# A change to a kernel

A Trainium2 kernel in raw Bass. Each change is traced through the code before it is run; then its result is given, and at the end why.

## The inputs

From the reference program:

~~~python
kernel_name = 'mk_perceiver_d1_seqx_r2_a5fb83'
~~~

The reference program's inputs, by name, type and shape:

~~~text
x: float32 [1, 256, 1024]
ctx_2048: float32 [1, 25088, 1024]
mask_BxS2_bk0: bool [1, 25088]
L0_attn_Wqa: float32 [1024, 256]
L0_attn_Wqb: float32 [256, 3072]
L0_attn_Wkva: float32 [1024, 320]
L0_attn_Wkvb: float32 [256, 4096]
L0_attn_Wout: float32 [2048, 1024]
L0_ffn_gate_w: float32 [1024, 8]
L0_ffn_w1: float32 [8, 1024, 4096]
L0_ffn_b1: float32 [8, 4096]
L0_ffn_w2: float32 [8, 4096, 1024]
L0_ffn_b2: float32 [8, 1024]
L0_ffn_wd: float32 [8, 1024, 32]
L0_ffn_wu: float32 [8, 32, 1024]
L0_ffn_sw1: float32 [1024, 4096]
L0_ffn_sb1: float32 [4096]
L0_ffn_sw2: float32 [4096, 1024]
L0_ffn_sb2: float32 [1024]
L0_ffn_swd: float32 [1024, 32]
L0_ffn_swu: float32 [32, 1024]
~~~

## The kernel

This version passes the check below. Parts that the changes do not touch are left out, as marked.

~~~python
from contextlib import ExitStack
import concourse.bass as bass
from concourse import mybir
F32 = mybir.dt.float32
F32R = mybir.dt.float32r
BF16 = mybir.dt.bfloat16
I32 = mybir.dt.int32
U32 = mybir.dt.uint32
U8 = mybir.dt.uint8
ALU = mybir.AluOpType
ACT = mybir.ActivationFunctionType
X = mybir.AxisListType.X
P = 128
D = 1024
TOK = 256
NT = TOK // P
NC = D // P
HALF = 512
KEYS = 25088
NBLK = KEYS // HALF
KJ = HALF // P
NLIST = 56
H = 16
NOPE = 128
ROPE = 64
QH = NOPE + ROPE
RANK = 256
NR = RANK // P
E = 8
TOPK = 2
CAP = int(TOK * 1.25 / E)
SLOTS = TOPK * CAP
F = 4096
NF = F // P
AR = 32
TILE = 4096
HT = TILE // 2
STEPS = F // HALF
RAW = 6
SPLIT = 3
ROUND = [("s1", 0), ("w1", 0)] + [x for k in range(1, STEPS) for x in (("w1", k), ("w2", k - 1))]\
    + [("s2", 0), ("w2", STEPS - 1)]
NHALF = 2 * len(ROUND)
assert NHALF % RAW == 0 and NHALF % SPLIT == 0
FIRST_HALF = {tile: 2 * n for n, tile in enumerate(ROUND)}
COMBINE = 9
COMB_BANKS = (4, 3, 7, 2)
TURN = 3
S_BANKS = (5, 6, 7, 0)
NEG = -1e30
SCALE = QH ** -0.5
EPS = 1e-5
C_ID, C_UP, C_CAUS = 0, 128, 256
C_COS, C_SIN = 384, 448
C_I8, C_I40, C_BNO = 512, 520, 560
NCONST = 560 + NBLK
def build(nc, x, ctx, mask, Wqa, Wqb, Wkva, Wkvb, Wout, gate_w, w1, b1, w2, b2, wd, wu,
          sw1, sb1, sw2, sb2, swd, swu, consts, out):
    with ExitStack() as stack:
        def sb(name, shape, dt=F32):
            return stack.enter_context(nc.sbuf_tensor(name, shape, dt))
        def sem(name):
            return stack.enter_context(nc.semaphore(name))
        x_sb = sb("x_sb", [P, NT, D])
# ... lines 65 to 91 left out
        slot_w = sb("slot_w", [SLOTS, E])
        slot_w_e = sb("slot_w_e", [SLOTS, 1])
# ... lines 94 to 123 left out
        def sb_early(name, shape, dt=F32):
            return early.enter_context(nc.sbuf_tensor(name, shape, dt))
# ... lines 126 to 128 left out
        h = projecting.enter_context(nc.sbuf_tensor("h", [P, 2 * NT * D], F32))
        hN = h[:, 0:NT * D].rearrange("p (t d) -> p t d", t=NT)
        hT = h[:, NT * D:2 * NT * D].rearrange("p (c t) -> p c t", c=NC)
        def part_of(memory):
            def part(at, shape, rows=P):
                n = 1
                for s in shape:
                    n *= s
                v = memory[0:rows, at:at + n]
                if len(shape) == 2:
                    return v.rearrange("p (a b) -> p a b", a=shape[0])
                if len(shape) == 3:
                    return v.rearrange("p (a b c) -> p a b c", a=shape[0], b=shape[1])
                return v
            return part
        part = part_of(arena)
# ... lines 145 to 169 left out
        projecting.close()
        attn_s = [sb_early(f"attn_{n}", [P, 2, TOK], F32R) for n in ("hi", "lo")]
        wout_s = [sb_early(f"wout_{n}", [P, 2, D], F32R) for n in ("hi", "lo")]
        early.close()
        hT_s = [sb(f"hT_{n}", [P, NC, TOK], F32R) for n in ("hi", "lo")]
        w_s = [sb(f"w_{n}", [P, SPLIT, HT], F32R) for n in ("hi", "lo")]
        raw = sb("raw", [P, RAW, HT])
        sel = sb("sel", [P, NT, E * SLOTS])
        xs_s = [sb(f"xs_{n}", [P, NC, SLOTS], F32R) for n in ("hi", "lo")]
        hid_s = [sb(f"hid_{n}", [P, 2, 4, SLOTS], F32R) for n in ("hi", "lo")]
        shid_s = [sb(f"shid_{n}", [P, 4, TOK], F32R) for n in ("hi", "lo")]
        y_s = [sb(f"y_{n}", [SLOTS, 2, HALF], F32R) for n in ("hi", "lo")]
        ct_e = sb("ct_e", [SLOTS, TOK], F32R)
        late = sb("late", [P, 8464])
        late_part = part_of(late)
        fN = late_part(0, [NT, D])
        a_sb = late_part(6992, [HALF], rows=SLOTS)
        fT = late_part(2048, [NC, TOK])
        combT = late_part(2048, [E, TOK], rows=SLOTS)
        selw = late_part(4096, [NT, E * SLOTS])
        shid = late_part(4096, [4, TOK])
        xs = late_part(7824, [NC, SLOTS])
        hid = late_part(7504, [4, SLOTS])
        wd_sb = late_part(5376, [NC, AR])
        wub_sb = late_part(5632, [2, HALF], rows=AR + 1)
        ga = late_part(6656, [SLOTS], rows=AR + 1)
        gs = late_part(6736, [TOK], rows=AR + 1)
        ps = stack.enter_context(nc.psum_tensor("ps", [P, 8, HALF], F32))
        consts_in, x_in, mask_in, small_in = sem("consts_in"), sem("x_in"), sem("mask_in"), sem("small_in")
        dve_chain = sem("dve_chain")
        ones_set, constb_set = sem("ones_set"), sem("constb_set")
        any_ready, any_ps, list_ready = sem("any_ready"), sem("any_ps"), sem("list_ready")
        b1_ps, b1T_ready = sem("b1_ps"), sem("b1T_ready")
        ln_var_ready = [sem(f"ln_var_ready{n}") for n in range(3)]
        ln_sd_ready = [sem(f"ln_sd_ready{n}") for n in range(3)]
        ln_h_ready = [sem(f"ln_h_ready{n}") for n in range(3)]
        lnT_ps = [sem(f"lnT_ps{n}") for n in range(3)]
# ... lines 207 to 231 left out
        wout_used = sem("wout_used")
        x2_ready = sem("x2_ready")
        gate_ps, g_neg_ready, g_exp_ready = sem("gate_ps"), sem("g_neg_ready"), sem("g_exp_ready")
        onehot_ready, pos_ps, sel_ready = sem("onehot_ready"), sem("pos_ps"), sem("sel_ready")
        combT_ps, combT_ready = sem("combT_ps"), sem("combT_ready")
        gate_in, swd_used = sem("gate_in"), sem("swd_used")
        norm_hi, norm_lo = sem("norm_hi"), sem("norm_lo")
        raw_in = [sem(f"raw_in{s}") for s in range(RAW)]
        w_hi_done, w_lo_done, w_used = sem("w_hi_done"), sem("w_lo_done"), sem("w_used")
        wd_in, wub_in = sem("wd_in"), sem("wub_in")
        gather_ps, xs_hi_done, xs_ready = sem("gather_ps"), sem("xs_hi_done"), sem("xs_ready")
        adapt_ps, ga_ready, gs_ready = sem("adapt_ps"), sem("ga_ready"), sem("gs_ready")
        a_copied, a_turned = sem("a_copied"), sem("a_turned")
        gelu_done, b1e_ready = sem("gelu_done"), sem("b1e_ready")
        hid_hi_done, hid_ready = sem("hid_hi_done"), sem("hid_ready")
        sgelu_done, shid_hi_done, shid_ready = sem("sgelu_done"), sem("shid_hi_done"), sem("shid_ready")
        slot_w_ps, y_hi_done = sem("slot_w_ps"), sem("y_hi_done")
        y_ps, y_ready, ct_ready = sem("y_ps"), sem("y_ready"), sem("ct_ready")
        comb_ps, comb_added, sh_added = sem("comb_ps"), sem("comb_added"), sem("sh_added")
        sh_ps, out_ready, out_stored = sem("sh_ps"), sem("out_ready"), sem("out_stored")
        ctx_v = ctx.rearrange("(b p j) d -> b p j d", p=P, j=KJ)
        mask_rows_v = mask.rearrange("(b n) -> b n", n=HALF)
        out_v = out.rearrange("a (t p) d -> p (a t) d", p=P)
        def half_source(e, n):
            (kind, k), x = ROUND[n // 2], n % 2
            if kind == "w1":
                return w1[bass.ds(e, 1)].rearrange("a (c p) f -> p (a c) f", p=P)[:, 4 * x:4 * x + 4, k * HALF:(k + 1) * HALF]
            if kind == "w2":
                return w2[bass.ds(e, 1)].rearrange("a (k x j p) d -> k x p (a j) d", x=2, j=2, p=P)[k, x]
            if kind == "s1":
                return sw1.rearrange("(c p) (s x f) -> s x p c f", p=P, s=STEPS, x=2)[bass.ds(e, 1), x]\
                    .rearrange("a p c f -> (a p) c f")
            return sw2.rearrange("(s x j p) d -> s x p j d", x=2, j=2, p=P)[bass.ds(e, 1), x].rearrange("a p j d -> (a p) j d")
        def half_view(v, n):
            return v.rearrange("p (c f) -> p c f", c={"w1": 4, "w2": 2, "s1": 8, "s2": 2}[ROUND[n // 2][0]])
        out_sb = late_part(4096, [NT, D])
        block = stack.enter_context(nc.Block())
        @block.sync
        def _(sp):
            sp.dma_start(mask_blocks[:, :], mask_rows_v[1:1 + NBLK, :]).then_inc(mask_in, 16)
            sp.dma_start(cst[:, :], consts).then_inc(consts_in, 16)
            sp.dma_start(x_sb[:, :, :], x.rearrange("a (t p) d -> p (a t) d", p=P)).then_inc(x_in, 16)
            sp.dma_start(b1_raw[:, 0:2, :], b1.rearrange("e (f q) -> (e f) q", q=P).rearrange("(a r) q -> r a q", r=P))\
                .then_inc(small_in, 16)
# ... lines 276 to 293 left out
            for s in range(4):
                sp.dma_start(wout_sb[:, 4 * s:4 * s + 4, :],
                             Wout[s * HALF:(s + 1) * HALF, :].rearrange("(h p) n -> p h n", p=P)).then_inc(wout_in[s], 16)
            sp.wait_ge(qk_ps, H)
            for n in range(RAW):
                sp.dma_start(half_view(raw[:, n, :], n), half_source(0, n)).then_inc(raw_in[n], 16)
            sp.wait_ge(x2_ready, NT * 2)
            sp.dma_start(wd_sb, swd.rearrange("(c p) r -> p c r", p=P)).then_inc(wd_in, 16)
            sp.dma_start(wub_sb[0:AR].rearrange("p a b -> p (a b)"), wu[0]).then_inc(wub_in, 16)
            sp.dma_start(wub_sb[AR:AR + 1].rearrange("p a b -> p (a b)"), b2[0:1, :]).then_inc(wub_in, 16)
            sp.wait_ge(adapt_ps, 1)
            sp.dma_start(wd_sb, wd[0].rearrange("(c p) r -> p c r", p=P)).then_inc(wd_in, 16)
            def load(e, n, source_e, m):
                sp.wait_ge(w_lo_done, NHALF * e + n + 1)
                sp.dma_start(half_view(raw[:, m % RAW, :], m), half_source(source_e, m)).then_inc(raw_in[m % RAW], 16)
            with sp.Fori(0, E - 1) as e:
                for n in range(NHALF):
                    if n + RAW < NHALF:
                        load(e, n, e, n + RAW)
                    else:
                        load(e, n, e + 1, n + RAW - NHALF)
                    if n == 10:
                        sp.wait_ge(adapt_ps, e + 2)
                        sp.dma_start(wd_sb, wd[bass.ds(e + 1, 1)].rearrange("a (c p) r -> p (a c) r", p=P)).then_inc(wd_in, 16)
                sp.wait_ge(y_ps, e + 2)
                sp.dma_start(wub_sb[0:AR].rearrange("p a b -> p (a b)"),
                             wu[bass.ds(e + 1, 1)].rearrange("a r d -> (a r) d")).then_inc(wub_in, 16)
                sp.dma_start(wub_sb[AR:AR + 1].rearrange("p a b -> p (a b)"), b2[bass.ds(e + 1, 1), :])\
                    .then_inc(wub_in, 16)
            for n in range(NHALF - RAW):
                load(E - 1, n, E - 1, n + RAW)
            sp.wait_ge(y_ps, E + 1)
            sp.dma_start(wub_sb[0:AR].rearrange("p a b -> p (a b)"), swu).then_inc(wub_in, 16)
            sp.dma_start(wub_sb[AR:AR + 1].rearrange("p a b -> p (a b)"), sb2.rearrange("(a d) -> a d", a=1))\
                .then_inc(wub_in, 16)
            for t in range(NT):
                for a in range(2):
                    sp.wait_ge(out_ready, 2 * t + a + 1)
                    sp.dma_start(out_v[:, t, a * HALF:(a + 1) * HALF], out_sb[:, t, a * HALF:(a + 1) * HALF])\
                        .then_inc(out_stored, 16)
            sp.wait_ge(out_stored, 16 * NT * 2)
        @block.scalar
        def _(act):
            def layernorm_sd(n):
                act.wait_ge(ln_var_ready[n], 1)
                nc.scalar.activation(ln_sd[:, :], ln_var[:, :], ACT.Sqrt).then_inc(ln_sd_ready[n], 1)
            def layernorm_drain(n, scale, hT=hT):
                for t in range(NT):
                    act.wait_ge(lnT_ps[n], 2 * t + 1)
                    nc.scalar.activation(hT[:, 0:4, t * P:(t + 1) * P], ps[:, 2 * t, :].rearrange("p (c q) -> p c q", c=4),
                                         ACT.Copy, scale=scale).then_inc(lnT_act[n], 1)
# ... lines 345 to 351 left out
            with act.Fori(0, pairs) as i:
# ... lines 353 to 356 left out
                for q in range(NT):
# ... lines 358 to 361 left out
                    act.wait_ge(t_filled[0], 10 * i + 8 + q + 1)
                    nc.scalar.activation(probT[:, q, 0:HALF], ps[:, 4, :], ACT.Copy).then_inc(t_drained[0], 1)
            layernorm_sd(1)
            layernorm_drain(1, 1.0)
            act.wait_ge(proj_ps, 1)
            nc.scalar.activation(qaT, ps[:, 4, :].rearrange("p (k t) -> p k t", k=NR), ACT.Copy).then_inc(qaT_ready, 1)
            def queries_turned(t):
                act.wait_ge(qpeT_ps, t + 1)
                nc.scalar.activation(q_peT[:, :, t * P:(t + 1) * P],
                                     ps[:, 2 * t:2 * t + 2, :].rearrange("p b (h q) -> p (b h) q", h=4), ACT.Copy)\
                    .then_inc(qpeT_ready, 1)
# ... lines 373 to 403 left out
            def gathered_hi(count):
                act.wait_ge(gather_ps, count)
                nc.scalar.activation(xs_s[0][:, :, :].rearrange("p (a c) s -> p a (c s)", a=2), ps[:, 0:2, 0:4 * SLOTS],
                                     ACT.Copy).then_inc(xs_hi_done, 1)
                nc.scalar.activation(xs.rearrange("p (a c) s -> p a (c s)", a=2), ps[:, 0:2, 0:4 * SLOTS], ACT.Copy)\
                    .then_inc(xs_hi_done, 1)
            def weigh_hi(count):
                act.wait_ge(y_ps, count)
                act.wait_ge(ct_ready, count)
                nc.scalar.activation(y_s[0][:, :, :], ps[0:SLOTS, 3:5, :], ACT.Copy, scale=slot_w_e[:, 0:1]).then_inc(y_hi_done, 1)
            def half(e, n):
                at = NHALF * e + n
                act.wait_ge(raw_in[n % RAW], 16 * (NHALF // RAW * e + n // RAW + 1))
                act.wait_ge(w_used, at + 1)
                nc.scalar.activation(w_s[0][:, n % SPLIT, :], raw[:, n % RAW, :], ACT.Copy).then_inc(w_hi_done, 1)
                if n == 3:
                    act.wait_ge(w_used, NHALF * e + 2 + SPLIT)
                    act.wait_ge(b1e_ready, e + 1)
                    for j in range(4):
                        last = nc.scalar.activation(shid[:, j, :], ps[:, 5 + j // 2, (j % 2) * TOK:(j % 2 + 1) * TOK],
                                                    ACT.Gelu, bias=b1_e[:, NF + j:NF + j + 1])
                    last.then_inc(sgelu_done, 1)
                if n == 4:
                    act.wait_ge(adapt_ps, e + 2)
                    nc.scalar.activation(ga[0:AR, :], ps[0:AR, 7, 0:SLOTS], ACT.Gelu).then_inc(ga_ready, 1)
                if n == 5:
                    act.wait_ge(sgelu_done, e + 1)
                    nc.scalar.activation(shid_s[0][:, :, :], shid, ACT.Copy).then_inc(shid_hi_done, 1)
                for k in range(STEPS):
                    first = FIRST_HALF["w1", k]
                    if n == first + 3:
                        act.wait_ge(w_used, NHALF * e + first + 2 + SPLIT)
                        nc.scalar.activation(a_sb, ps[0:SLOTS, k % 2, :], ACT.Copy).then_inc(a_copied, 1)
                    if n == first + 4:
                        act.wait_ge(a_turned, STEPS * e + k + 1)
                        for j in range(4):
                            last = nc.scalar.activation(hid[:, j, :], ps[:, 2, j * SLOTS:(j + 1) * SLOTS], ACT.Gelu,
                                                        bias=b1_e[:, 4 * k + j:4 * k + j + 1])
                        last.then_inc(gelu_done, 1)
# ... lines 443 to 446 left out
            for t in range(NT):
                nc.scalar.activation(hT_s[0][:, :, t * P:(t + 1) * P], fT[:, :, t * P:(t + 1) * P], ACT.Copy)\
                    .then_inc(norm_hi, 1)
            act.sem_inc(gelu_done, 1)
            half(0, 0)
            half(0, 1)
            act.wait_ge(g_neg_ready, 1)
            for t in range(NT):
                nc.scalar.activation(g_exp[:, t, :], ps[:, 4, t * E:(t + 1) * E], ACT.Exp, bias=g_neg[:, t:t + 1],
                                     accum_out=g_sum[:, t:t + 1]).then_inc(g_exp_ready, 1)
            act.wait_ge(adapt_ps, 1)
            nc.scalar.activation(gs[0:AR, :], ps[0:AR, 7, 0:TOK], ACT.Gelu).then_inc(gs_ready, 1)
            gathered_hi(1)
            act.wait_ge(norm_lo, NT)
            for n in range(4):
                bank = COMB_BANKS[n]
                act.wait_ge(combT_ps, n + 1)
                nc.scalar.activation(combT[:, 2 * n:2 * n + 2, :],
                                     ps[0:SLOTS, bank, :].rearrange("p (e t) -> p e t", e=2), ACT.Copy).then_inc(combT_ready, 1)
            weigh_hi(1)
            with act.Fori(0, E - 1) as e:
                for n in range(2, NHALF):
                    half(e, n)
                for n in range(2):
                    half(e + 1, n)
                weigh_hi(e + 2)
                gathered_hi(e + 2)
            for n in range(2, NHALF):
                half(E - 1, n)
            weigh_hi(E + 1)
        @block.vector
        def _(dve):
            chain = [0]
            def link(ins):
                chain[0] += 1
                ins.then_inc(dve_chain, 1)
                dve.wait_ge(dve_chain, chain[0])
            def layernorm(n, hN=hN):
                for t in range(NT):
                    for a in range(2):
                        last = nc.vector.bn_stats(ln_st[:, t, a, :], x_sb[:, t, a * HALF:(a + 1) * HALF])
                link(last)
                for t in range(NT):
                    last = nc.vector.bn_aggr(ln_mv[:, t, :], ln_st[:, t, :, :].rearrange("p a s -> p (a s)"))
                link(last)
                nc.vector.tensor_scalar(ln_var[:, :], ln_mv[:, :, 1], EPS, None, ALU.add).then_inc(ln_var_ready[n], 1)
                dve.wait_ge(ln_sd_ready[n], 1)
                link(nc.vector.reciprocal(ln_rs[:, :], ln_sd[:, :]))
                for t in range(NT):
                    nc.vector.tensor_scalar(hN[:, t, :], x_sb[:, t, :], ln_mv[:, t, 0:1], ln_rs[:, t:t + 1],
                                            ALU.subtract, ALU.mult).then_inc(ln_h_ready[n], 1)
            def layernorm_drain(n, scale, hT=hT):
                for t in range(NT):
                    dve.wait_ge(lnT_ps[n], 2 * t + 2)
                    nc.vector.tensor_scalar(hT[:, 4:8, t * P:(t + 1) * P],
                                            ps[:, 2 * t + 1, :].rearrange("p (c q) -> p c q", c=4),
                                            scale, None, ALU.mult).then_inc(lnT_dve[n], 1)
            nc.vector.memset(onesf[:, :], 1.0).then_inc(ones_set, 1)
            nc.vector.memset(onesb[:, :], 1.0).then_inc(ones_set, 1)
# ... lines 506 to 533 left out
            with dve.Fori(0, pairs) as i:
                for b in range(2):
                    dve.wait_ge(mrow_in[b], 16 * i + 16)
                    nc.vector.tensor_scalar(bias_row[0:1, b, :].rearrange("o (j p) -> o j p", j=KJ),
                                            mask_row[0:1, b, :].rearrange("o (p j) -> o j p", j=KJ),
                                            -NEG, NEG, ALU.mult, ALU.add).then_inc(bias_ready, 1)
                for b in range(2):
                    for c in range(1, NC, 2):
# ... lines 542 to 556 left out
                for q in range(NT):
                    dve.wait_ge(t_filled[1], 10 * i + 8 + q + 1)
                    nc.vector.tensor_copy(probT[:, q, HALF:2 * HALF], ps[:, 5, :]).then_inc(t_drained[1], 1)
                for q in range(NT):
                    one = slice(q, q + 1)
# ... lines 562 to 568 left out
                    nc.vector.scalar_tensor_tensor(out=acc, in0=acc, scalar=alpha[:, one], in1=ps[:, bank:bank + 2, :],
                                                   op0=ALU.mult, op1=ALU.add).then_inc(o_added[q], 1)
            for q in range(NT):
                dve.wait_ge(o_added[q], pairs + 1)
# ... lines 573 to 582 left out
            def rotate(out_even, out_odd, even, odd, cosv, sinv, shape):
                n = shape[0] * shape[1]
                tmp = [rope_tmp[:, k, 0:n].rearrange("p (a b) -> p a b", a=shape[0]) for k in range(4)]
                nc.vector.tensor_tensor(tmp[0], even, cosv, ALU.mult)
                nc.vector.tensor_tensor(tmp[1], odd, sinv, ALU.mult)
                nc.vector.tensor_tensor(tmp[2], even, sinv, ALU.mult)
                link(nc.vector.tensor_tensor(tmp[3], odd, cosv, ALU.mult))
                nc.vector.tensor_tensor(out_even, tmp[0], tmp[1], ALU.subtract)
                return nc.vector.tensor_tensor(out_odd, tmp[2], tmp[3], ALU.add)
# ... lines 592 to 609 left out
            for s in range(H + 4):
                if 0 <= s - 1 < H:
# ... lines 612 to 620 left out
                    nc.vector.tensor_scalar(p_sb[:, g % 2, 1:3, :], p_sb[:, g % 2, 1:3, :], s_inv[:, g % 2, 1:2], None,
                                            ALU.mult).then_inc(hp_ready, 1)
                if 0 <= s - 2 < H:
                    g = s - 2
# ... lines 625 to 642 left out
            def gathered_lo(count):
                dve.wait_ge(xs_hi_done, 2 * count)
                nc.vector.tensor_tensor(xs_s[1][:, :, :].rearrange("p (a c) s -> p a (c s)", a=2), ps[:, 0:2, 0:4 * SLOTS],
                                        xs_s[0][:, :, :].bitcast(F32).rearrange("p (a c) s -> p a (c s)", a=2), ALU.subtract)\
                    .then_inc(xs_ready, 1)
            def weigh_lo(count):
                dve.wait_ge(y_hi_done, count)
                nc.vector.scalar_tensor_tensor(out=y_s[1][:, :, :], in0=ps[0:SLOTS, 3:5, :], scalar=slot_w_e[:, 0:1],
                                               in1=y_s[0][:, :, :].bitcast(F32), op0=ALU.mult, op1=ALU.subtract).then_inc(y_ready, 1)
            def add_expert(e, rows):
                for r in rows:
                    dve.wait_ge(comb_ps, 4 * e + r + 1)
                    to = x_sb[:, r // 2, (r % 2) * HALF:(r % 2 + 1) * HALF]
                    nc.vector.tensor_tensor(to, to, ps[:, (5, 6, 7, 5)[r], :], ALU.add).then_inc(comb_added, 1)
            def half(e, n):
                at = NHALF * e + n
                dve.wait_ge(w_hi_done, at + 1)
                nc.vector.tensor_tensor(w_s[1][:, n % SPLIT, :], raw[:, n % RAW, :], w_s[0][:, n % SPLIT, :].bitcast(F32),
                                        ALU.subtract).then_inc(w_lo_done, 1)
                if n == 0:
                    dve.wait_ge(gelu_done, STEPS * e + 1)
                    nc.vector.tensor_copy(b1_e[:, 0:NF], b1T[:, bass.ds(e * NF, NF)])
                    nc.vector.tensor_copy(b1_e[:, NF:NF + 4], b1T[:, bass.ds(e * 4 + E * NF, 4)]).then_inc(b1e_ready, 1)
                for k in range(STEPS):
                    if n == FIRST_HALF["w1", k] + 4:
                        dve.wait_ge(gelu_done, STEPS * e + k + 2)
                        nc.vector.tensor_copy(hid_s[0][:, k % 2, :, :], hid).then_inc(hid_hi_done, 1)
                        dve.wait_ge(hid_hi_done, STEPS * e + k + 1)
                        nc.vector.tensor_tensor(hid_s[1][:, k % 2, :, :], hid, hid_s[0][:, k % 2, :, :].bitcast(F32),
                                                ALU.subtract).then_inc(hid_ready, 1)
                if n in (7, 9):
                    dve.wait_ge(shid_hi_done, e + 1)
                    two = slice(n - 7, n - 5)
                    nc.vector.tensor_tensor(shid_s[1][:, two, :], shid[:, two, :], shid_s[0][:, two, :].bitcast(F32),
                                            ALU.subtract).then_inc(shid_ready, 1)
                if n == COMBINE + 2:
                    add_expert(e, (0, 1, 2))
                if n == COMBINE + 5:
                    add_expert(e, (3,))
                    nc.vector.tensor_copy(slot_w_e[:, :], slot_w[:, bass.ds(e, 1)])
                    nc.vector.tensor_copy(ct_e[:, :], combT[:, bass.ds(e, 1), :].rearrange("p a t -> p (a t)"))\
                        .then_inc(ct_ready, 1)
            def add_shared(e):
                dve.wait_ge(w_used, NHALF * e + FIRST_HALF["s2", 0] + 2 + SPLIT)
                for r in range(2 * NT):
                    to = x_sb[:, r // 2, (r % 2) * HALF:(r % 2 + 1) * HALF]
                    nc.vector.scalar_tensor_tensor(out=to, in0=ps[:, S_BANKS[r], :], scalar=0.2, in1=to,
                                                   op0=ALU.mult, op1=ALU.add).then_inc(sh_added, 1)
            layernorm(2, fN)
            nc.vector.memset(ga[AR:AR + 1, :], 1.0)
            nc.vector.memset(gs[AR:AR + 1, :], 1.0)
            nc.vector.memset(ct_e[:, :].bitcast(F32), 0.0)
            nc.vector.memset(slot_w_e[:, :], 0.0)
            layernorm_drain(2, 1.0, fT)
            dve.wait_ge(norm_hi, NT)
            for t in range(NT):
                at = (slice(None), slice(None), slice(t * P, (t + 1) * P))
                nc.vector.tensor_tensor(hT_s[1][at], fT[at], hT_s[0][at].bitcast(F32), ALU.subtract).then_inc(norm_lo, 1)
            dve.wait_ge(b1T_ready, 1)
            half(0, 0)
            dve.wait_ge(gate_ps, 1)
            link(nc.vector.tensor_reduce(g_max[:, :], ps[:, 4, 0:NT * E].rearrange("p (t e) -> p t e", t=NT), X, ALU.max))
            nc.vector.tensor_scalar(g_neg[:, :], g_max[:, :], -1.0, None, ALU.mult).then_inc(g_neg_ready, 1)
            dve.wait_ge(g_exp_ready, NT)
            link(nc.vector.reciprocal(g_inv[:, :], g_sum[:, :]))
            for t in range(NT):
                last = nc.vector.tensor_scalar(probs[:, t, :], g_exp[:, t, :], g_inv[:, t:t + 1], None, ALU.mult)
# ... lines 710 to 713 left out
            for t in range(NT):
                last = nc.vector.max_index(top_i[:, t, :], top_v[:, t, :], probs[:, t, :])
            link(last)
            link(nc.vector.tensor_copy(top_f[:, :, :], top_i[:, :, :]))
            for t in range(NT):
                for k in range(TOPK):
                    last = nc.vector.tensor_scalar(onehot[:, t, :, k], cst[:, C_I8:C_I8 + E], top_f[:, t, k:k + 1], None,
                                                   ALU.is_equal)
            link(last)
            flat = onehot[:, :, :, :].rearrange("p t e k -> p t (e k)")
            nc.vector.tensor_copy(onehotb[:, :, :], flat).then_inc(onehot_ready, 1)
            link(nc.vector.tensor_scalar(far[:, :, :], flat, -1000.0, 1000.0, ALU.mult, ALU.add))
            half(0, 1)
            dve.wait_ge(pos_ps, 1)
            link(nc.vector.tensor_tensor(slot[:, :, :], far[:, :, :],
                                         ps[:, 2, 0:NT * E * TOPK].rearrange("p (t n) -> p t n", t=NT), ALU.add))
            for t in range(NT):
                last = nc.vector.tensor_tensor(sel[:, t, :].rearrange("p (n s) -> p n s", s=CAP),
                                               cst[:, C_I40:C_I40 + CAP].unsqueeze(1).broadcast_to([P, E * TOPK, CAP]),
                                               slot[:, t, :].unsqueeze(2).broadcast_to([P, E * TOPK, CAP]), ALU.is_equal)
            link(last)
            for t in range(NT):
                for k in range(TOPK):
                    one = [v.rearrange("p (e k s) -> p e k s", e=E, k=TOPK)[:, :, k, :]
                           for v in (sel[:, t, :], selw[:, t, :])]
                    nc.vector.tensor_scalar(one[1], one[0], top_v[:, t, k:k + 1], None, ALU.mult).then_inc(sel_ready, 1)
            gathered_lo(1)
            dve.wait_ge(combT_ready, 4)
            dve.wait_ge(slot_w_ps, 1)
            link(nc.vector.tensor_copy(slot_w[:, :], ps[0:SLOTS, 4, 0:E]))
            nc.vector.memset(ps[0:SLOTS, 3:5, :], 0.0).then_inc(y_ps, 1)
            dve.sem_inc(ct_ready, 1)
            dve.sem_inc(sh_added, 1)
            weigh_lo(1)
            with dve.Fori(0, E - 1) as e:
                for n in range(2, NHALF):
                    half(e, n)
                add_shared(e)
                for n in range(2):
                    half(e + 1, n)
                weigh_lo(e + 2)
                gathered_lo(e + 2)
            for n in range(2, NHALF):
                half(E - 1, n)
            add_shared(E - 1)
            weigh_lo(E + 1)
            add_expert(E, range(2 * NT))
            dve.wait_ge(comb_added, 4 * E + 4)
            for r in range(2 * NT):
                t, a = r // 2, r % 2
                dve.wait_ge(sh_ps, r + 1)
                nc.vector.scalar_tensor_tensor(out=out_sb[:, t, a * HALF:(a + 1) * HALF], in0=ps[:, S_BANKS[r], :], scalar=0.2,
                                               in1=x_sb[:, t, a * HALF:(a + 1) * HALF], op0=ALU.mult, op1=ALU.add)\
                    .then_inc(out_ready, 1)
        @block.tensor
        def _(pe):
            mm, turn = nc.tensor.matmul, nc.tensor.transpose
            def layernorm_turn(n, hN=hN):
                for t in range(NT):
                    pe.wait_ge(ln_h_ready[n], t + 1)
                    for a in range(2):
                        for c in range(4):
                            cc = 4 * a + c
                            last = turn(ps[:, 2 * t + a, c * P:(c + 1) * P], hN[:, t, cc * P:(cc + 1) * P], ident)
                        last.then_inc(lnT_ps[n], 1)
                pe.wait_ge(lnT_act[n], NT)
                pe.wait_ge(lnT_dve[n], NT)
# ... lines 781 to 784 left out
            mm(ps[0:1, 6, 0:NBLK], any_blk[:, :], cst[0:NBLK, C_BNO:C_BNO + NBLK], start=True, stop=True)
            mm(ps[:, 6, 64:65], onesf[0:NBLK, :], any_blk[:, :], start=True, stop=True).then_inc(any_ps, 1)
            layernorm_turn(0)
            pe.wait_ge(small_in, 32)
# ... lines 789 to 795 left out
                def turn_keys(b, c):
                    if c == 0:
                        pe.wait_ge(ctx_in[b], 16 * i + 16)
                    pe.wait_ge(t_drained[c % 2], 10 * i + 4 * b + c // 2 + 1)
                    for j in range(KJ):
                        last = turn(ps[:, 4 + c % 2, j * P:(j + 1) * P], ctx_t[b][:, j, c * P:(c + 1) * P], ident)
                    last.then_inc(t_filled[c % 2], 1)
                def score(b, c):
                    pe.wait_ge(t_drained[c % 2], 10 * i + 4 * b + c // 2 + 2)
                    for q in range(NT):
                        mm(ps[:, 2 * q + b, :], hT[:, c, q * P:(q + 1) * P], kT[b][:, c, :], start=(c == 0), stop=False)
# ... lines 807 to 864 left out
            def turn_queries(t):
                pe.wait_ge(q_rot_ready, 2 * t + 2)
                for m in range(H // 2):
                    last = turn(ps[:, 2 * t + m // 4, (m % 4) * P:(m % 4 + 1) * P],
                                q_rot[:, 2 * m:2 * m + 2, :].rearrange("p h n -> p (h n)"), ident)
                last.then_inc(qpeT_ps, 1)
# ... lines 871 to 886 left out
            def head_project(g):
                if g >= 1:
                    pe.wait_ge(qk_ready, g)
                for k in range(NR):
                    mm(ps[:, 4, 0:TOK], wqb_sb[:, k, g, 0:NOPE], qaT[:, k, :], start=(k == 0), stop=(k == NR - 1))
                for k in range(NR):
                    last = mm(ps[:, 4, TOK:2 * TOK], wkvb_sb[:, k, g, 0:NOPE], compT[:, k, :],
                              start=(k == 0), stop=(k == NR - 1))
                last.then_inc(qk_ps, 1)
            def head_scores(g):
                pe.wait_ge(qk_ready, g + 1)
                if g >= 1:
                    pe.wait_ge(hexp_ready, g)
                r = slice(ROPE * (g % 2), ROPE * (g % 2) + ROPE)
                for t in range(NT):
                    to, keys = ps[:, 5, t * P:(2 * t + 1) * P], (t + 1) * P
                    mm(to, qkT[:, g % 2, t * P:(t + 1) * P], qkT[:, g % 2, TOK:TOK + keys], start=True, stop=False)
                    mm(to, q_peT[r, g // 2, t * P:(t + 1) * P], k_peT[r, 0:keys], start=False, stop=False)
                    last = mm(ps[:, 5, 2 * t * P:(2 * t + 1) * P], identb[:, :], causalb[:, :], start=False, stop=True)
                last.then_inc(hs_ps, 1)
            def head_turn(g):
                pe.wait_ge(hp_ready, g + 1)
                if g >= 1:
                    pe.wait_ge(pT_ready, g)
                for m in range(3):
                    last = turn(ps[:, 6, m * P:(m + 1) * P], p_sb[:, g % 2, m, :], ident)
                last.then_inc(pT_ps, 1)
            def head_values(g):
                pe.wait_ge(pT_ready, g + 1)
                if g >= 1:
                    pe.wait_ge(ho_ready, g)
                mm(ps[:, 7, 0:TOK], v_sb[:, 0, g, :], pT_sb[:, g % 2, 0:2, :].rearrange("p a k -> p (a k)"), start=True, stop=False)
                mm(ps[:, 7, P:TOK], v_sb[:, 1, g, :], pT_sb[:, g % 2, 2, :], start=False, stop=True).then_inc(ho_ps, 1)
            def head_out(g):
                pe.wait_ge(ho_ready, g + 1)
                pe.wait_ge(wout_lo_done, g + 1)
                for t in range(NT):
                    for part, wpart in ((0, 0), (1, 0), (0, 1)):
                        for a in range(2):
                            last = mm(ps[:, 2 * t + a, :], attn_s[part][:, g % 2, t * P:(t + 1) * P],
                                      wout_s[wpart][:, g % 2, a * HALF:(a + 1) * HALF],
                                      start=(g == 0 and part == 0 and wpart == 0), stop=(g == H - 1 and wpart == 1))
                last.then_inc(wout_used, 1)
            for s in range(H + 4):
# ... lines 931 to 934 left out
                for lag, stage in enumerate((head_project, head_scores, head_turn, head_values, head_out)):
                    if 0 <= s - lag < H:
                        stage(s - lag)
            pe.sem_inc(w_used, SPLIT)
            def gather(e):
                for c in range(NC):
                    for t in range(NT):
                        last = mm(ps[:, c // 4, (c % 4) * SLOTS:(c % 4 + 1) * SLOTS], fN[:, t, c * P:(c + 1) * P],
                                  sel[:, t, bass.ds(e * SLOTS, SLOTS)], start=(t == 0), stop=(t == NT - 1))
                last.then_inc(gather_ps, 1)
            def combine(e, rows):
                pe.wait_ge(y_ready, e + 1)
                pe.wait_ge(ct_ready, e + 1)
                for r in rows:
                    if r == 3:
                        pe.wait_ge(comb_added, 4 * e + 1)
                    for part in range(2):
                        last = mm(ps[:, (5, 6, 7, 5)[r], :], ct_e[:, (r // 2) * P:(r // 2 + 1) * P], y_s[part][:, r % 2, :],
                                  start=(part == 0), stop=(part == 1))
                    last.then_inc(comb_ps, 1)
            def adapter(e):
                pe.wait_ge(xs_ready, e + 1)
                pe.wait_ge(wd_in, 16 * e + 32)
                for c in range(NC):
                    last = mm(ps[0:AR, 7, 0:SLOTS], wd_sb[:, c, :], xs[:, c, :], start=(c == 0), stop=(c == NC - 1))
                last.then_inc(adapt_ps, 1)
            def half(e, n):
                (kind, k), x = ROUND[n // 2], n % 2
                hi, lo = (half_view(w[:, n % SPLIT, :], n) for w in w_s)
                if kind == "w2" and x == 0:
                    pe.wait_ge(hid_ready, STEPS * e + k + 1)
                if kind == "s2" and x == 0:
                    pe.wait_ge(shid_ready, 2 * e + 2)
                if kind == "w2" and k == 0 and x == 0:
                    pe.wait_ge(y_ready, e + 1)
                pe.wait_ge(w_lo_done, NHALF * e + n + 1)
                if kind == "w1":
                    to = ps[0:SLOTS, k % 2, :]
# ... lines 973 to 977 left out
                elif kind == "w2":
                    for j in range(2):
                        for part in range(2):
                            for a in range(2):
                                mm(ps[0:SLOTS, 3 + a, :], hid_s[part][:, k % 2, 2 * x + j, :], hi[:, j, a * HALF:(a + 1) * HALF],
                                   start=(k == 0 and x == 0 and j == 0 and part == 0), stop=False)
                    for j in range(2):
                        for a in range(2):
                            last = mm(ps[0:SLOTS, 3 + a, :], hid_s[0][:, k % 2, 2 * x + j, :], lo[:, j, a * HALF:(a + 1) * HALF],
                                      start=False, stop=False)
                elif kind == "s1":
                    for j in range(2):
                        for c in range(NC):
                            for w, act_part in ((hi, 0), (hi, 1), (lo, 0)):
                                last = mm(ps[:, 5 + x, j * TOK:(j + 1) * TOK], w[:, c, j * P:(j + 1) * P],
                                          hT_s[act_part][:, c, :], start=(c == 0 and act_part == 0 and w is hi),
                                          stop=(c == NC - 1 and w is lo))
                else:
                    for w, parts in ((hi, (0, 1)), (lo, (0,))):
                        for j in range(2):
                            for part in parts:
                                for r in range(2 * NT):
                                    last = mm(ps[:, S_BANKS[r], :], shid_s[part][:, 2 * x + j, (r // 2) * P:(r // 2 + 1) * P],
                                              w[:, j, (r % 2) * HALF:(r % 2 + 1) * HALF],
                                              start=(x == 0 and j == 0 and part == 0 and w is hi), stop=(x == 1 and j == 1 and w is lo))
                last.then_inc(w_used, 1)
                for q in range(STEPS):
                    if n == FIRST_HALF["w1", q] + 2:
                        pe.wait_ge(a_copied, STEPS * e + q + 1)
                        for j in range(4):
                            last = turn(ps[:, 2, j * SLOTS:(j + 1) * SLOTS], a_sb[:, j * P:(j + 1) * P], ident[0:SLOTS, 0:SLOTS])
                        last.then_inc(a_turned, 1)
                if n == COMBINE:
                    pe.wait_ge(ga_ready, e + 1)
                    pe.wait_ge(sgelu_done, e + 1)
                    combine(e, (0, 1, 2))
                if n == COMBINE + 3:
                    combine(e, (3,))
                if n == FIRST_HALF["s2", 0] - 1:
                    pe.wait_ge(comb_added, 4 * e + 4)
                if n == FIRST_HALF["w2", STEPS - 1] + 1:
                    pe.wait_ge(wub_in, 32 * e + 32)
                    for a in range(2):
                        last = mm(ps[0:SLOTS, 3 + a, :], ga, wub_sb[:, a, :], start=False, stop=True)
                    last.then_inc(y_ps, 1)
            layernorm_turn(2, fN)
            pe.wait_ge(gate_in, 16)
# ... lines 1025 to 1028 left out
            last.then_inc(gate_ps, 1)
            pe.wait_ge(wd_in, 16)
            for c in range(NC):
                last = mm(ps[0:AR, 7, 0:TOK], wd_sb[:, c, :], fT[:, c, :], start=(c == 0), stop=(c == NC - 1))
# ... lines 1033 to 1038 left out
            mm(ps[:, 2, n:2 * n], onesb[:, :], onehotb[:, 0, :], start=True, stop=False)
            mm(ps[:, 2, n:2 * n], upperb[:, :], onehotb[:, 1, :], start=False, stop=True).then_inc(pos_ps, 1)
            half(0, 1)
            pe.wait_ge(sel_ready, NT * TOPK)
# ... lines 1043 to 1052 left out
            for e in range(E):
                for t in range(NT):
                    last = mm(ps[0:SLOTS, 4, e:e + 1], selw[:, t, e * SLOTS:(e + 1) * SLOTS], onesf[:, 0:1],
                              start=(t == 0), stop=(t == NT - 1))
            last.then_inc(slot_w_ps, 1)
            pe.wait_ge(combT_ready, 4)
            adapter(0)
            with pe.Fori(0, E - 1) as e:
                for n in range(2, NHALF):
                    half(e, n)
                pe.wait_ge(sh_added, 4 * e + 5)
                gather(e + 1)
                for n in range(2):
                    half(e + 1, n)
                adapter(e + 1)
            for n in range(2, NHALF):
                half(E - 1, n)
            pe.wait_ge(sh_added, 4 * E + 1)
            combine(E, range(2 * NT))
            pe.wait_ge(wub_in, 32 * E + 32)
            pe.wait_ge(comb_added, 4 * E + 4)
            for r in range(2 * NT):
                mm(ps[:, S_BANKS[r], :], gs[:, (r // 2) * P:(r // 2 + 1) * P], wub_sb[:, r % 2, :], start=True, stop=True)\
                    .then_inc(sh_ps, 1)
_INS = ['x', 'ctx_2048', 'mask', 'L0_attn_Wqa', 'L0_attn_Wqb', 'L0_attn_Wkva', 'L0_attn_Wkvb', 'L0_attn_Wout',
        'L0_ffn_gate_w', 'L0_ffn_w1', 'L0_ffn_b1', 'L0_ffn_w2', 'L0_ffn_b2', 'L0_ffn_wd', 'L0_ffn_wu', 'L0_ffn_sw1',
        'L0_ffn_sb1', 'L0_ffn_sw2', 'L0_ffn_sb2', 'L0_ffn_swd', 'L0_ffn_swu', 'consts']
_OUTS = [((1, TOK, D), 'float32')]
def constants(np):
    c = np.zeros((P, NCONST), np.float32)
    c[:, C_ID:C_ID + P] = np.eye(P)
    c[:, C_UP:C_UP + P] = np.triu(np.ones((P, P)), 1)
    c[:, C_CAUS:C_CAUS + P] = np.triu(np.full((P, P), NEG), 1)
# ... lines 1086 to 1094 left out
def kernel(**inputs):
# ... lines 1096 to 1105 left out
    for name in _INS:
        a = _np.ascontiguousarray(given[name])
        arrays[f"in_{name}_dram"] = a
        args.append(nc.dram_tensor(f"in_{name}_dram", a.shape, _mybir.dt.from_np(a.dtype), kind="ExternalInput").ap())
    for i, (shape, dtype) in enumerate(_OUTS):
        dt = _mybir.dt.from_np(_np.dtype(dtype))
        args.append(nc.dram_tensor(f"out_{i}_dram", shape, dt, kind="ExternalOutput").ap())
# ... lines 1113 to 1117 left out
~~~

## The check

Each version is built for the chip and then run in the instruction-level simulator with its race detector on. The run must end, and the outputs must be finite and agree with the reference within bounds. A version can fail by a data race, a semaphore race, a deadlock, NaN or inf, wrong values, a read of memory that it has not written, or a refusal by the build. The simulator fills memory that was never written with NaN and refuses most reads of bytes that still belong to an earlier tile. The race detector takes semaphore waits and drains, with what follows from them, as order. Queue order serves between TensorE's matmuls and transposes, except in the row-tile case below; on another engine it does not order a compute instruction's write after an earlier compute instruction's read, whatever the distance. It also counts as data races, when nothing orders them, two engines on one PSUM bank and 32-partition quadrant, reads included; two matmuls from different row tiles of one tiling mode into one bank and quadrant; and two Pool instructions in which different Q7 cores both read or both write the same 16 partitions, the cores being counted from each operand's start partition. A wait on an engine's compute instruction covers its earlier compute instructions. Most reads of SBUF or PSUM bytes last written under another tensor's name are refused, padding included.

## Change 1, to the kernel above

~~~diff
--- before.py
+++ after.py
@@ -180,7 +180,7 @@
         shid_s = [sb(f"shid_{n}", [P, 4, TOK], F32R) for n in ("hi", "lo")]
         y_s = [sb(f"y_{n}", [SLOTS, 2, HALF], F32R) for n in ("hi", "lo")]
         ct_e = sb("ct_e", [SLOTS, TOK], F32R)
-        late = sb("late", [P, 8464])
+        late = sb("late", [P, 9488])
         late_part = part_of(late)
         fN = late_part(0, [NT, D])
         a_sb = late_part(6992, [HALF], rows=SLOTS)
@@ -194,6 +194,7 @@
         wub_sb = late_part(5632, [2, HALF], rows=AR + 1)
         ga = late_part(6656, [SLOTS], rows=AR + 1)
         gs = late_part(6736, [TOK], rows=AR + 1)
+        swub_sb = late_part(8464, [2, HALF], rows=AR + 1)
         ps = stack.enter_context(nc.psum_tensor("ps", [P, 8, HALF], F32))
         consts_in, x_in, mask_in, small_in = sem("consts_in"), sem("x_in"), sem("mask_in"), sem("small_in")
         dve_chain = sem("dve_chain")
@@ -238,7 +239,7 @@
         norm_hi, norm_lo = sem("norm_hi"), sem("norm_lo")
         raw_in = [sem(f"raw_in{s}") for s in range(RAW)]
         w_hi_done, w_lo_done, w_used = sem("w_hi_done"), sem("w_lo_done"), sem("w_used")
-        wd_in, wub_in = sem("wd_in"), sem("wub_in")
+        wd_in, wub_in, swub_in = sem("wd_in"), sem("wub_in"), sem("swub_in")
         gather_ps, xs_hi_done, xs_ready = sem("gather_ps"), sem("xs_hi_done"), sem("xs_ready")
         adapt_ps, ga_ready, gs_ready = sem("adapt_ps"), sem("ga_ready"), sem("gs_ready")
         a_copied, a_turned = sem("a_copied"), sem("a_turned")
@@ -248,7 +249,7 @@
         slot_w_ps, y_hi_done = sem("slot_w_ps"), sem("y_hi_done")
         y_ps, y_ready, ct_ready = sem("y_ps"), sem("y_ready"), sem("ct_ready")
         comb_ps, comb_added, sh_added = sem("comb_ps"), sem("comb_added"), sem("sh_added")
-        sh_ps, out_ready, out_stored = sem("sh_ps"), sem("out_ready"), sem("out_stored")
+        out_ready, out_stored = sem("out_ready"), sem("out_stored")
         ctx_v = ctx.rearrange("(b p j) d -> b p j d", p=P, j=KJ)
         mask_rows_v = mask.rearrange("(b n) -> b n", n=HALF)
         out_v = out.rearrange("a (t p) d -> p (a t) d", p=P)
@@ -301,6 +302,9 @@
             sp.dma_start(wd_sb, swd.rearrange("(c p) r -> p c r", p=P)).then_inc(wd_in, 16)
             sp.dma_start(wub_sb[0:AR].rearrange("p a b -> p (a b)"), wu[0]).then_inc(wub_in, 16)
             sp.dma_start(wub_sb[AR:AR + 1].rearrange("p a b -> p (a b)"), b2[0:1, :]).then_inc(wub_in, 16)
+            sp.dma_start(swub_sb[0:AR].rearrange("p a b -> p (a b)"), swu).then_inc(swub_in, 16)
+            sp.dma_start(swub_sb[AR:AR + 1].rearrange("p a b -> p (a b)"), sb2.rearrange("(a d) -> a d", a=1))\
+                .then_inc(swub_in, 16)
             sp.wait_ge(adapt_ps, 1)
             sp.dma_start(wd_sb, wd[0].rearrange("(c p) r -> p c r", p=P)).then_inc(wd_in, 16)
             def load(e, n, source_e, m):
@@ -322,10 +326,6 @@
                     .then_inc(wub_in, 16)
             for n in range(NHALF - RAW):
                 load(E - 1, n, E - 1, n + RAW)
-            sp.wait_ge(y_ps, E + 1)
-            sp.dma_start(wub_sb[0:AR].rearrange("p a b -> p (a b)"), swu).then_inc(wub_in, 16)
-            sp.dma_start(wub_sb[AR:AR + 1].rearrange("p a b -> p (a b)"), sb2.rearrange("(a d) -> a d", a=1))\
-                .then_inc(wub_in, 16)
             for t in range(NT):
                 for a in range(2):
                     sp.wait_ge(out_ready, 2 * t + a + 1)
@@ -456,6 +456,7 @@
                                      accum_out=g_sum[:, t:t + 1]).then_inc(g_exp_ready, 1)
             act.wait_ge(adapt_ps, 1)
             nc.scalar.activation(gs[0:AR, :], ps[0:AR, 7, 0:TOK], ACT.Gelu).then_inc(gs_ready, 1)
+            half(0, 2)
             gathered_hi(1)
             act.wait_ge(norm_lo, NT)
             for n in range(4):
@@ -463,15 +464,15 @@
                 act.wait_ge(combT_ps, n + 1)
                 nc.scalar.activation(combT[:, 2 * n:2 * n + 2, :],
                                      ps[0:SLOTS, bank, :].rearrange("p (e t) -> p e t", e=2), ACT.Copy).then_inc(combT_ready, 1)
-            weigh_hi(1)
+            act.wait_ge(slot_w_ps, 1)
             with act.Fori(0, E - 1) as e:
-                for n in range(2, NHALF):
+                for n in range(SPLIT, NHALF):
                     half(e, n)
-                for n in range(2):
+                for n in range(SPLIT):
                     half(e + 1, n)
                 weigh_hi(e + 2)
                 gathered_hi(e + 2)
-            for n in range(2, NHALF):
+            for n in range(SPLIT, NHALF):
                 half(E - 1, n)
             weigh_hi(E + 1)
         @block.vector
@@ -692,7 +693,8 @@
             nc.vector.memset(ga[AR:AR + 1, :], 1.0)
             nc.vector.memset(gs[AR:AR + 1, :], 1.0)
             nc.vector.memset(ct_e[:, :].bitcast(F32), 0.0)
-            nc.vector.memset(slot_w_e[:, :], 0.0)
+            for y in y_s:
+                nc.vector.memset(y[:, :, :].bitcast(F32), 0.0)
             layernorm_drain(2, 1.0, fT)
             dve.wait_ge(norm_hi, NT)
             for t in range(NT):
@@ -724,6 +726,7 @@
             nc.vector.tensor_copy(onehotb[:, :, :], flat).then_inc(onehot_ready, 1)
             link(nc.vector.tensor_scalar(far[:, :, :], flat, -1000.0, 1000.0, ALU.mult, ALU.add))
             half(0, 1)
+            half(0, 2)
             dve.wait_ge(pos_ps, 1)
             link(nc.vector.tensor_tensor(slot[:, :, :], far[:, :, :],
                                          ps[:, 2, 0:NT * E * TOPK].rearrange("p (t n) -> p t n", t=NT), ALU.add))
@@ -740,31 +743,28 @@
             gathered_lo(1)
             dve.wait_ge(combT_ready, 4)
             dve.wait_ge(slot_w_ps, 1)
-            link(nc.vector.tensor_copy(slot_w[:, :], ps[0:SLOTS, 4, 0:E]))
-            nc.vector.memset(ps[0:SLOTS, 3:5, :], 0.0).then_inc(y_ps, 1)
+            nc.vector.tensor_copy(slot_w[:, :], ps[0:SLOTS, 4, 0:E])
+            for s in (y_ps, y_hi_done, y_ready):
+                dve.sem_inc(s, 1)
             dve.sem_inc(ct_ready, 1)
             dve.sem_inc(sh_added, 1)
-            weigh_lo(1)
             with dve.Fori(0, E - 1) as e:
-                for n in range(2, NHALF):
+                for n in range(SPLIT, NHALF):
                     half(e, n)
                 add_shared(e)
-                for n in range(2):
+                for n in range(SPLIT):
                     half(e + 1, n)
                 weigh_lo(e + 2)
                 gathered_lo(e + 2)
-            for n in range(2, NHALF):
+            for n in range(SPLIT, NHALF):
                 half(E - 1, n)
             add_shared(E - 1)
             weigh_lo(E + 1)
-            add_expert(E, range(2 * NT))
-            dve.wait_ge(comb_added, 4 * E + 4)
             for r in range(2 * NT):
                 t, a = r // 2, r % 2
-                dve.wait_ge(sh_ps, r + 1)
-                nc.vector.scalar_tensor_tensor(out=out_sb[:, t, a * HALF:(a + 1) * HALF], in0=ps[:, S_BANKS[r], :], scalar=0.2,
-                                               in1=x_sb[:, t, a * HALF:(a + 1) * HALF], op0=ALU.mult, op1=ALU.add)\
-                    .then_inc(out_ready, 1)
+                dve.wait_ge(comb_ps, 4 * E + r + 1)
+                nc.vector.tensor_tensor(out_sb[:, t, a * HALF:(a + 1) * HALF], x_sb[:, t, a * HALF:(a + 1) * HALF],
+                                        ps[:, S_BANKS[r], :], ALU.add).then_inc(out_ready, 1)
         @block.tensor
         def _(pe):
             mm, turn = nc.tensor.matmul, nc.tensor.transpose
@@ -942,14 +942,14 @@
                         last = mm(ps[:, c // 4, (c % 4) * SLOTS:(c % 4 + 1) * SLOTS], fN[:, t, c * P:(c + 1) * P],
                                   sel[:, t, bass.ds(e * SLOTS, SLOTS)], start=(t == 0), stop=(t == NT - 1))
                 last.then_inc(gather_ps, 1)
-            def combine(e, rows):
+            def combine(e, rows, banks=(5, 6, 7, 5)):
                 pe.wait_ge(y_ready, e + 1)
                 pe.wait_ge(ct_ready, e + 1)
                 for r in rows:
-                    if r == 3:
+                    if banks[r] in banks[:r]:
                         pe.wait_ge(comb_added, 4 * e + 1)
                     for part in range(2):
-                        last = mm(ps[:, (5, 6, 7, 5)[r], :], ct_e[:, (r // 2) * P:(r // 2 + 1) * P], y_s[part][:, r % 2, :],
+                        last = mm(ps[:, banks[r], :], ct_e[:, (r // 2) * P:(r // 2 + 1) * P], y_s[part][:, r % 2, :],
                                   start=(part == 0), stop=(part == 1))
                     last.then_inc(comb_ps, 1)
             def adapter(e):
@@ -993,13 +993,20 @@
                                           hT_s[act_part][:, c, :], start=(c == 0 and act_part == 0 and w is hi),
                                           stop=(c == NC - 1 and w is lo))
                 else:
+                    last_round = isinstance(e, int) and e == E - 1
+                    if last_round and x == 0:
+                        pe.wait_ge(swub_in, 32)
+                        for r in range(2 * NT):
+                            mm(ps[:, S_BANKS[r], :], gs[:, (r // 2) * P:(r // 2 + 1) * P], swub_sb[:, r % 2, :],
+                               start=True, stop=False)
                     for w, parts in ((hi, (0, 1)), (lo, (0,))):
                         for j in range(2):
                             for part in parts:
                                 for r in range(2 * NT):
+                                    first = x == 0 and j == 0 and part == 0 and w is hi
                                     last = mm(ps[:, S_BANKS[r], :], shid_s[part][:, 2 * x + j, (r // 2) * P:(r // 2 + 1) * P],
                                               w[:, j, (r % 2) * HALF:(r % 2 + 1) * HALF],
-                                              start=(x == 0 and j == 0 and part == 0 and w is hi), stop=(x == 1 and j == 1 and w is lo))
+                                              start=first and not last_round, stop=(x == 1 and j == 1 and w is lo))
                 last.then_inc(w_used, 1)
                 for q in range(STEPS):
                     if n == FIRST_HALF["w1", q] + 2:
@@ -1068,12 +1075,7 @@
             for n in range(2, NHALF):
                 half(E - 1, n)
             pe.wait_ge(sh_added, 4 * E + 1)
-            combine(E, range(2 * NT))
-            pe.wait_ge(wub_in, 32 * E + 32)
-            pe.wait_ge(comb_added, 4 * E + 4)
-            for r in range(2 * NT):
-                mm(ps[:, S_BANKS[r], :], gs[:, (r // 2) * P:(r // 2 + 1) * P], wub_sb[:, r % 2, :], start=True, stop=True)\
-                    .then_inc(sh_ps, 1)
+            combine(E, range(2 * NT), S_BANKS)
 _INS = ['x', 'ctx_2048', 'mask', 'L0_attn_Wqa', 'L0_attn_Wqb', 'L0_attn_Wkva', 'L0_attn_Wkvb', 'L0_attn_Wout',
         'L0_ffn_gate_w', 'L0_ffn_w1', 'L0_ffn_b1', 'L0_ffn_w2', 'L0_ffn_b2', 'L0_ffn_wd', 'L0_ffn_wu', 'L0_ffn_sw1',
         'L0_ffn_sb1', 'L0_ffn_sw2', 'L0_ffn_sb2', 'L0_ffn_swd', 'L0_ffn_swu', 'consts']
~~~

### Trace

1. The hunks, in order.
- `late` grows from 8464 to 9488 fp32 columns, and `swub_sb` is added at 8464 with 33 rows of 2×512.
- `swub_in` is added and `sh_ps` dropped, so the semaphore count is unchanged.
- SP loads `swu` and `sb2` into `swub_sb` early. The late load into `wub_sb` and its `y_ps` wait go.
- ACT runs `half(0, 2)` in the prelude, `weigh_hi(1)` becomes `wait_ge(slot_w_ps, 1)`, and the loops start at SPLIT = 3.
- DVE zeroes both `y_s` tiles instead of `slot_w_e` and runs `half(0, 2)` in the prelude. The linked `slot_w` copy loses its link. The memset of banks 3 and 4 goes, with `sem_inc` on `y_ps`, `y_hi_done` and `y_ready`; `weigh_lo(1)` goes.
- The DVE tail becomes one add into `out_sb` per row, on `comb_ps`.
- PE: `combine` takes banks. The last round's `s2` opens with gs × `swub_sb`. The tail is `combine(E, ..., S_BANKS)`.

2. Constants: CAP = 40, SLOTS = 80, ROUND has 18 entries, NHALF = 36. First halves: s1 0, w1[0] 2, w1[1] 4, w2[0] 6, w1[7] 28, w2[6] 30, s2 32, w2[7] 34.

3. Layout of `late`: `xs` is 7824 + 640 = 8464, and `swub_sb` is 8464 + 1024 = 9488, which fits exactly. Growth is 4096 bytes per partition. The visible late-phase tensors total 185,408 bytes, and `x_sb` adds 8192. Most of the remaining persistent tensors are in left-out lines, so the full sum cannot be formed. The Trainium skill's SBUF page gives about 208 KiB usable, and what is visible leaves about 19 KB.

4. `swub_sb` writes: do they land on live early bytes? They follow `sp.wait_ge(x2_ready, NT * 2)`, as the `wub_sb` loads do, after the attention output is consumed. Both DMAs increment `swub_in`, and PE waits for the full 32. Rows 0–31 and row 32 are all written, so K = 33 reads no unwritten byte.

5. Weight pipeline, first trip. ACT `half(0, 2)` needs `raw_in[2]` ≥ 16 and `w_used` ≥ 3. SP loads six halves up front and `pe.sem_inc(w_used, SPLIT)` gives 3. Before it ACT needs `adapt_ps` ≥ 1, which PE issues after `gate_ps` and `wd_in`. DVE's `half(0, 2)` waits `w_hi_done` ≥ 3. By then DVE has published `g_neg_ready`, `onehot_ready` and two `w_lo_done`, so neither ACT nor PE needs anything behind that wait. No cycle appears.

6. Middle trip, e = 3. ACT `half(4, 2)` needs `w_used` ≥ 147, which is 144 halves done, so through `half(3, 35)`. That half needs `w_lo_done` from DVE's `half(3, 35)`, before DVE reaches `add_shared(3)`. `add_shared(3)` waits `w_used` ≥ 145, met after `half(3, 33)`. Then `weigh_hi(5)` waits `y_ps` ≥ 5, which PE issues at n = 35. PE next waits `sh_added` ≥ 17 = 1 + 16, then runs `gather(4)`, halves 0 and 1, and `adapter(4)`, which waits `xs_ready` ≥ 5. ACT and DVE reach the gathered copies without needing PE's `half(4, 2)`. Last trip e = 6 is identical, and the tail runs 3 to 35. Each half is issued once per engine.

7. `y_s` zeroes: does `dve.sem_inc(s, 1)` on `y_ready` publish an unfinished memset? The increment is not attached to the memset, and the Trainium skill's PSUM page warns that a sequencer-only increment is no completion signal. However, DVE executes several `link` waits between (the `g_max` reduce, the reciprocal, the `sel` compare). Each waits on a later DVE instruction, which covers the memset. `combine(0)` therefore reads finished zeros in `y_s` and `ct_e`, giving zeros in banks 5, 6, 7, 5. The F32 bitcast memset of an F32R tile is the form `ct_e` uses.

8. Memset of `y_s` against old memory: the tile lies over closed early tensors. It comes after `layernorm(2, fN)`, which reads `x_sb` after the attention residual, so the `head_out` operands have been consumed through the semaphore chain. The left-out x2 lines are not guessed at.

9. Unlinked `slot_w` copy: is the read at n = 14 a same-engine race? Before it, DVE at n = 6 executes `dve.wait_ge(hid_hi_done, STEPS * e + k + 1)` on its own later copy, which covers the `slot_w` copy. Bank 4 is next written by PE at n = 6, after `hid_ready` ≥ 1, whose producer is also later than the copy. Thus both the RAW and the PSUM order hold.

10. The removed `slot_w_e` memset: its first reader is now `weigh_hi(2)`, after `ct_ready` ≥ 2, attached to the `ct_e` copy that follows `nc.vector.tensor_copy(slot_w_e[:, :], ...)` at e = 0. It is written first.

11. ACT lost waits on `y_ps` ≥ 1 and `ct_ready` ≥ 1. The danger is `shid` (4096–5120) written at n = 3 over `selw` (4096–5376), which PE reads. `act.wait_ge(slot_w_ps, 1)` follows the last `selw` matmul, and PE's `sel_ready` wait covers DVE's writes. This closes. Banks 3 and 4 no longer get a memset: w2[0] opens each with `start=True`, and bank 3's `combT` read is done by PE's `combT_ready` wait.

12. Mixed increments: can `y_hi_done` ≥ 2 be met two ways? It needs DVE's one plus ACT's first, and ACT's comes after `ct_ready` ≥ 2, later on DVE than the `sem_inc`. PE's first `y_ps` follows its wait `y_ready` ≥ 1, and DVE increments `y_ps` before `y_ready`. One way to meet each wait remains.

13. Shared adapter. Inside Fori `e` is not an int; only the tail's `half(E - 1, n)` has e = 7, so `last_round` is true once. At n = 32 gs (33×128) × `swub_sb` (33×512) writes banks 5, 6, 7, 0 with `start=True`, and every later s2 matmul has `start=False`. Those banks are free: `comb_added` ≥ 32 was waited at n = 31, and bank 0's last `a_sb` copy was waited at n = 26. `gs` was written long before, and PE has since waited on later ACT and DVE increments. `add_shared(7)` applies 0.2 to the whole sum, matching the former tail. Operands of both start at partition 0, like the existing `ga` matmul after 128-row ones.

14. Final combine: PE waits `sh_added` ≥ 33 = 1 + 32, so DVE has finished reading S_BANKS and writing `x_sb`. S_BANKS repeats no bank, so no `comb_added` wait arises; the default tuple still waits only at r = 3. `comb_ps` is 32 after eight rounds, and DVE waits 33 to 36. One PSUM input and one SBUF input is legal on the Vector engine.

15. `out_sb` (4096–6144) overlaps `shid`, `wd_sb` and half of `wub_sb`. The `wub_sb` and `wd_sb` readers are PE instructions earlier than the combine, covered by `comb_ps`. DVE's own `shid` reads at n = 7 and 9 reach PE through `shid_ready` and return through `comb_ps`. The `x_sb` read after `add_shared` is ordered through `sh_added` and `comb_ps`. `wub_in` ends at 256, which PE's last wait, 32·7 + 32, consumed.

16. Weighing: no step leaves an open fault. The riskiest new access is the unlinked `slot_w` copy out of bank 4, closed by `dve.wait_ge(hid_hi_done, ...)` and PE's `hid_ready` wait. The remaining doubt is the 4 KiB of unseen space and the hidden early tensors. The forecast is a pass.

Verdict before the run: it passes the check (chance of passing: 86 in 100).

### Result

The version passed the check.

## Why change 1 passed

A near version failed with a data race:

~~~text
RaceCondition: Single-core race (core 0)
WRITE(late) without proper synchronization with prior op READ(late) which is PE instruction #879, but this WRITE is only synchronized with PE instructions through #878.
Prior Instruction I-3492 :  PE Matmult wait:S[combT_ready]>=1 out=[dt.float32@ps_set+2048:[[4096, 80], [1, 1]]] in=[dt.float32@onesf_set:[[128, 128], [1, 1]], dt.float32@late_set+4096:[[9488, 128], [1, 80]]] start_tensor_calc=True stop_tensor_calc=False tile_size=(128, 128) tile_position=(0, 0) 
[cut]
~~~

From that version to this one:

~~~diff
--- before.py
+++ after.py
@@ -465,4 +465,5 @@
                 nc.scalar.activation(combT[:, 2 * n:2 * n + 2, :],
                                      ps[0:SLOTS, bank, :].rearrange("p (e t) -> p e t", e=2), ACT.Copy).then_inc(combT_ready, 1)
+            act.wait_ge(slot_w_ps, 1)
             with act.Fori(0, E - 1) as e:
                 for n in range(SPLIT, NHALF):
~~~

The easiest place to break was ACT's first write of `shid`. `shid = late_part(4096, [4, TOK])` lies over `selw = late_part(4096, [NT, E * SLOTS])`, which PE reads in the `slot_w_ps` matmuls. Before the change, `weigh_hi(1)` protected it: its `y_ps` wait was met by the memset that DVE issued after `dve.wait_ge(slot_w_ps, 1)`. The change removes `weigh_hi(1)`, and `act.wait_ge(slot_w_ps, 1)` takes over.

The near version lacks only that line. Its message names the read: a PE matmul on `late_set+4096`, 80 columns wide with `onesf` as the other operand, which is the first `slot_w` matmul. The WRITE's instruction is not printed; it is likely the `ACT.Gelu` into `shid` in ACT's `half(0, 3)`. ACT's other waits there reach no further: `combT_ps` covers the transposes before this matmul, which fits "through #878", and at n = 3 `w_used` ≥ 5 counts the initial 3 plus two halves, both earlier on PE.

The deciding rule is the checker's, seen in the message: a write needs a wait that covers the earlier read by another engine. `slot_w_ps` sits on the last of those matmuls, so the wait covers them all.

On a chip. No chip run of this version is shown, and a pass in the simulator leaves that open.

The trace in hindsight. The forecast was right. Step 11 decided it: it names `shid` 4096–5120 over `selw` 4096–5376 and the wait on `slot_w_ps`, exactly the pair behind the near version's message. The wording "true once" in step 13 is loose: `last_round` holds in both `s2` halves of the last round, n = 32 and 33, and `x == 0` keeps the gs matmuls to n = 32. Step 16 ranked the unlinked `slot_w` copy as the riskiest access, while the near version broke at step 11's overlap; both are closed. Recounts agree: 185,408 bytes, `w_used` 147 and 145, `sh_added` 17 and 33, `wub_in` 256. Steps 3 and 8 rest partly on left-out lines (the persistent tensors, the x2 lines), and step 5 on PE prelude lines not fully printed. The pass settles the space doubt, the load of `swub_sb` over early memory and the prelude order, for the build and simulator only.

To carry over. When a change removes a step whose waits also protected reused SBUF bytes, list the tiles that share those bytes and check that the next writer still has a wait that covers the last read, directly or through another engine.
